# A change to a kernel

A Trainium2 kernel in raw Bass. Each change is traced through the code before it is run; then its result is given, and at the end why.

## The inputs

From the reference program:

~~~python
kernel_name = 'mk_xattn_ffn_d1_seqx_r8_817af8'
~~~

The reference program's inputs, by name, type and shape:

~~~text
x: float32 [8, 256, 128]
ctx_1024: float32 [8, 256, 128]
L0_xattn_Wi_w: float32 [8, 384]
L0_xattn_Wi_b: float32 [8]
L0_xattn_Wf_w: float32 [8, 384]
L0_xattn_Wf_b: float32 [8]
L0_xattn_gn_w: float32 [128]
L0_xattn_gn_b: float32 [128]
L0_ffn_router_w: float32 [128, 8]
L0_ffn_w1: float32 [8, 128, 128]
L0_ffn_w2: float32 [8, 128, 128]
L0_ffn_shared_gate_up: float32 [128, 256]
L0_ffn_shared_down: float32 [128, 128]
L0_ffn_shared_gate_w: float32 [128, 1]
~~~

## The kernel

This version passes the check below. Parts that the changes do not touch are left out, as marked.

~~~python
import numpy as np
from contextlib import ExitStack
import concourse.bass as bass
from concourse import mybir
B, S, D = 8, 256, 128
H, HD = 8, 16
E = 8
P = 128
C = 64
NT = B * S // P
TPB = S // P
NC = S // C
VW = HD + 1
HW = H * VW
GRP = 4
NG = NT // GRP
FIRST = (0, 2)
COUNT = (2, 6)
ROW0 = (0, 64)
BH = ROW0[1] + COUNT[1] * H
SLOTS = BH // H
LOGS = 8
QB = 4
W1P = 5
EPS = 1e-5
NEG = -1e30
NP = 3
KG = H * NP
KM = KG + NP
KE = KM + C
KR = 96
NF = B // 2
NS = E + 1
NH = E + 2
WIDE = 2 * S
K_ID = 0
K_IOTA = K_ID + P
K_ONE = K_IOTA + E
K_HALF = K_ONE + 1
K_MASK = K_HALF + TPB * H
K_COLS = K_MASK + HW
def xattn_moe(nc, x_d, ctx_d, wi_d, wf_d, bi_d, bf_d, gnw_d, gnb_d, router_d, gate_d, w1_d, w2_d, gu_d,
# ... lines 43 to 45 left out
    ALU, ACT, AX = mybir.AluOpType, mybir.ActivationFunctionType, mybir.AxisListType
    ctx = ExitStack()
    with ctx:
        def sb(name, shape, dt=f32):
            return ctx.enter_context(nc.sbuf_tensor(name, shape, dt))
        def sem(name):
            return ctx.enter_context(nc.semaphore(name))
# ... lines 53 to 94 left out
        T_EM, T_WQ, T_WK = 0, 2, 4
# ... lines 96 to 101 left out
        mr = sb("mr", [P, 2, H, S], bf16)
        qblk = sb("qblk", [P, QB, 2, H, S], f16)
        dd = sb("dd", [P, 2, TPB, H, C])
        ct = sb("ct", [P, 2, TPB, H, C])
# ... lines 106 to 117 left out
        newt = sb("newt", [P, TPB * H])
        yw = sb("yw", [P, 2, TPB, D])
        x2 = sb("x2", [P, NT, D])
        xg = x2
        st2 = sb("st2", [P, NT, 6])
        mv2 = sb("mv2", [P, NT, 2])
        ve2 = sb("ve2", [P, NT])
        nm2 = sb("nm2", [P, NT])
        rs2 = sb("rs2", [P, NT])
        sh2 = sb("sh2", [P, NT])
        xn = q
        xnT2 = sb("xnT2", [P, 2, 2, WIDE], f16)
        lg = sb("lg", [P, GRP, NS])
        top = sb("top", [P, GRP, 8])
        tix = sb("tix", [P, GRP, 8], u32)
        lm = sb("lm", [P, GRP, NS])
        ex = sb("ex", [P, GRP, NS])
        eq1 = sb("eq1", [P, GRP, E])
        eq2 = sb("eq2", [P, GRP, E])
        sden = sb("sden", [P, GRP, 2])
        rden = sb("rden", [P, GRP, 2])
        comb = sb("comb", [P, 2, GRP, NS])
        hh = sb("hh", [P, NS, WIDE])
        ob = xs
        ident = const[:, K_ID:K_ID + P]
        iota = const[:, K_IOTA:K_IOTA + E]
        mask = const[:, K_MASK:K_MASK + HW]
        one = const[:, K_ONE:K_ONE + 1]
        neghalf = const[:, K_HALF:K_HALF + TPB * H]
        bank = [ctx.enter_context(nc.psum_tensor(f"bank{i}", [P, 512], f32)) for i in range(8)]
        pS, pP, pC, pX = bank[0], bank[1], bank[2], bank[3]
        pO, pH = bank[4:6], bank[6:8]
        pD = (pS, pP)
        QBANK = (pH[0], pO[0], pH[0], pO[0])
        CBANK = (pH[1], pO[1], pH[1], pO[1])
        ROWS = (pP, pO[0])
        FACT = (pC, pO[1])
        consts_in, gatew_in, bias_in, gn_in, ffn_in = sem("consts_in"), sem("gatew_in"), sem("bias_in"), \
            sem("gn_in"), sem("ffn_in")
        x_in = [sem(f"x_in{g}") for g in range(NG)]
        ctx_in = [sem(f"ctx_in{g}") for g in range(NG)]
        m_in, q_in = sem("m_in"), [sem(f"q_in{i}") for i in range(B // 2)]
        outer_in, w1_in, out_done = sem("outer_in"), sem("w1_in"), sem("out_done")
        g_in = [sem(f"g_in{b}") for b in range(B)]
        zeros_set, zeros_late, ones_set = sem("zeros_set"), sem("zeros_late"), sem("ones_set")
        stats1_ready, var1_ready, rstd1_ready = sem("stats1_ready"), sem("var1_ready"), sem("rstd1_ready")
        shift1_ready = [sem(f"shift1_ready{g}") for g in range(NG)]
        q_ready = [sem(f"q_ready{g}") for g in range(NG)]
        qT_done, kT_done, qT_hi, kT_hi, qT_lo, kT_lo = (sem(n) for n in (
            "qT_done", "kT_done", "qT_hi", "kT_hi", "qT_lo", "kT_lo"))
        qT_copied = sem("qT_copied")
        wgT_done, wgT_copied, wg_split = sem("wgT_done"), sem("wgT_copied"), sem("wg_split")
        gates_done, gtok_ready, gateT_done = sem("gates_done"), sem("gtok_ready"), sem("gateT_done")
        abs_ready, exp_ready, ln_ready, forget_ready = sem("abs_ready"), sem("exp_ready"), sem("ln_ready"), \
            sem("forget_ready")
        csum_ready, gg_ready, m_ready, negR_ready, md_ready = sem("csum_ready"), sem("gg_ready"), sem("m_ready"), \
            sem("negR_ready"), sem("md_ready")
        fac_ready, em_ready = sem("fac_ready"), sem("em_ready")
        gplanes_ready, mplanes_ready, pairs_done = sem("gplanes_ready"), sem("mplanes_ready"), sem("pairs_done")
        tokT_done, tok_ready = sem("tokT_done"), sem("tok_ready")
        w1_hi, w1_lo, wr_split = sem("w1_hi"), sem("w1_lo"), sem("wr_split")
        dve_chain, pool_chain = sem("dve_chain"), sem("pool_chain")
        cen_ready, vcen_done, vx_ready, kw_ready, decay_ready = sem("cen_ready"), sem("vcen_done"), sem("vx_ready"), sem("kw_ready"), \
            sem("decay_ready")
        scores_done, ct_ready = sem("scores_done"), sem("ct_ready")
        state_done, cst_ready, intra_done, inter_done = sem("state_done"), sem("cst_ready"), sem("intra_done"), \
            sem("inter_done")
        ti_ready, y_ready, den_ready, sq_ready, ve_ready = sem("ti_ready"), sem("y_ready"), sem("den_ready"), \
            sem("sq_ready"), sem("ve_ready")
        yw_ready, rstd_ready, xg_ready, x2_ready = sem("yw_ready"), sem("rstd_ready"), sem("xg_ready"), \
            sem("x2_ready")
        log_ready, rough_ready, root_ready = sem("log_ready"), sem("rough_ready"), sem("root_ready")
        ve2_ready, rstd2_ready, shift2_ready, xn_ready = sem("ve2_ready"), sem("rstd2_ready"), \
            sem("shift2_ready"), sem("xn_ready")
        xnT_done, xnT_hi, xnT_lo = sem("xnT_done"), sem("xnT_hi"), sem("xnT_lo")
        logits_done, lg_ready, lm_ready, ex_ready = sem("logits_done"), sem("lg_ready"), sem("lm_ready"), \
            sem("ex_ready")
        chosen_ready, comb_ready = sem("chosen_ready"), sem("comb_ready")
        down_half, acc_half = sem("down_half"), sem("acc_half")
        hid_done, silu_ready, up_ready, down_done, acc_ready = sem("hid_done"), sem("silu_ready"), \
            sem("up_ready"), sem("down_done"), sem("acc_ready")
        x_v = x_d.rearrange("b (t p) d -> p (b t) d", p=P)
        c_v = ctx_d.rearrange("b (t p) d -> p (b t) d", p=P)
        o_v = out_d.rearrange("b (t p) d -> p (b t) d", p=P)
        block = ctx.enter_context(nc.Block())
        def rows_of(hf):
            return slice(ROW0[hf], ROW0[hf] + COUNT[hf] * H)
        def batches_of(hf):
            return slice(FIRST[hf], FIRST[hf] + COUNT[hf])
        def slots_of(hf):
            return slice(ROW0[hf] // H, ROW0[hf] // H + COUNT[hf])
        def part(b):
            return 1 if b >= FIRST[1] else 0
        def batch_rows(b):
            a = ROW0[part(b)] + (b - FIRST[part(b)]) * H
            return slice(a, a + H)
        def wait_root(eng, b):
            if b < LOGS:
                eng.wait_ge(root_ready, b + 1)
            else:
                eng.wait_ge(rstd_ready, b - LOGS + 1)
        def tiles_of(g):
            return slice(g * GRP, (g + 1) * GRP)
        def tokens_of(g):
            return slice(g * GRP * P, (g + 1) * GRP * P)
        @block.sync
        def _(sp):
            def load_x(g):
                sp.dma_start(xs[:, tiles_of(g), :], x_v[:, tiles_of(g), :]).then_inc(x_in[g], 16)
            def load_ctx(g):
                sp.dma_start(cx[:, tiles_of(g), :], c_v[:, tiles_of(g), :]).then_inc(ctx_in[g], 16)
            def q_planes(i, part):
                if i % 2:
                    sp.wait_ge(zeros_late, QB - 1)
                else:
                    sp.wait_ge(zeros_set, 1)
                    sp.wait_ge(zeros_late, 1)
                sp.wait_ge(qT_hi, i + 1)
                sp.wait_ge(qT_lo, i + 1)
                if i >= 2:
                    sp.wait_ge(scores_done, TPB * (2 * i - 2))
                k = 2 * i % QB
                for h in range(part * H // 2, (part + 1) * H // 2):
                    r = slice(h * HD, (h + 1) * HD)
                    sp.dma_start(qblk[r, k:k + 2, :, h, :],
                                 qT2[r, 2 * i:2 * i + 2])\
                        .then_inc(q_in[i], 16)
            def m_plane(i, p):
                sp.wait_ge(mplanes_ready, NP * part(2 * i) + p + 1)
                r = slice(batch_rows(2 * i).start, batch_rows(2 * i + 1).stop)
                sp.dma_start(mr[KG + p:KG + p + 1, 0:2], pm[r, p]).then_inc(m_in, 16)
            def g_rows(b):
                sp.wait_ge(outer_in, 48)
                sp.wait_ge(gplanes_ready, part(b) + 1)
                sp.dma_start(gl[0:KG, b * S:(b + 1) * S],
                             pg[batch_rows(b)].rearrange("h p s -> h (p s)")).then_inc(g_in[b], 16)
            def m_rows(i):
                sp.wait_ge(outer_in, 48)
                if i:
                    sp.wait_ge(pairs_done, TPB * 2 * i)
                m_plane(i, 0)
                m_plane(i, 1)
            def m_row(i):
                m_plane(i, 2)
            def load_outer():
                sp.dma_start(gl[0:KR, :].bitcast(u16), gl_d).then_inc(outer_in, 16)
                for k in range(2):
                    sp.dma_start(mr[0:KR, k].rearrange("k h s -> k (h s)").bitcast(u16), mr_d).then_inc(outer_in, 16)
            def load_norm():
                sp.dma_start(gnw[:, :], gnw_d).then_inc(gn_in, 16)
                sp.dma_start(gnb[:, :], gnb_d).then_inc(gn_in, 16)
            def load_up():
                sp.dma_start(w1[:, 0:E, :], w1_d.rearrange("e d f -> d e f")).then_inc(w1_in, 16)
                sp.dma_start(w1[:, E:E + 2, :], gu_d.rearrange("d (g f) -> d g f", g=2)).then_inc(w1_in, 16)
            def load_down():
                sp.dma_start(wr[:, 0:E], router_d).then_inc(ffn_in, 16)
                sp.dma_start(wr[:, E:E + 1], gate_d).then_inc(ffn_in, 16)
                sp.dma_start(w2[:, 0:E, :], w2_d.rearrange("e f d -> f e d")).then_inc(ffn_in, 16)
                sp.dma_start(w2[:, E, :], down_d).then_inc(ffn_in, 16)
            def store(f):
                if f == NF - 1:
                    sp.wait_ge(acc_half, 1)
                    sp.dma_start(o_v[:, f * GRP:f * GRP + TPB, :], ob[:, f * GRP:f * GRP + TPB]).then_inc(out_done, 16)
                else:
                    sp.wait_ge(acc_ready, NS * (f + 1))
                    sp.dma_start(o_v[:, tiles_of(f), :], ob[:, tiles_of(f)]).then_inc(out_done, 16)
            load_x(0)
            load_ctx(0)
            load_x(1)
            load_ctx(1)
            load_x(2)
            load_ctx(2)
            load_x(3)
            load_ctx(3)
            sp.dma_start(bi[:, :], bi_d).then_inc(bias_in, 16)
            sp.dma_start(bf[:, :], bf_d).then_inc(bias_in, 16)
            load_outer()
            load_norm()
            q_planes(0, 0)
            q_planes(0, 1)
            load_down()
            load_up()
            g_rows(0)
            m_rows(0)
            g_rows(1)
            m_row(0)
            q_planes(1, 0)
            q_planes(1, 1)
            m_rows(1)
            m_row(1)
            g_rows(2)
            g_rows(3)
            g_rows(4)
            g_rows(5)
            g_rows(6)
            g_rows(7)
            q_planes(2, 0)
            q_planes(2, 1)
            m_rows(2)
            m_row(2)
            q_planes(3, 0)
            q_planes(3, 1)
            m_rows(3)
            m_row(3)
            store(0)
            store(1)
            store(2)
            store(3)
            sp.wait_ge(out_done, 16 * (NF + 1))
        @block.gpsimd
        def _(pool):
            G = nc.gpsimd
            chain = [0]
            def link(ins):
                chain[0] += 1
                ins.then_inc(pool_chain, 1)
                pool.wait_ge(pool_chain, chain[0])
            def root(g):
                s = tiles_of(g)
                pool.wait_ge(consts_in, 16)
                pool.wait_ge(var1_ready, g + 1)
                G.tensor_tensor(rs1[:, s], ve1[:, s], neghalf[:, 0:GRP], ALU.pow).then_inc(rstd1_ready, 1)
            def shift(g):
                s = tiles_of(g)
                pool.wait_ge(rstd1_ready, g + 1)
                G.tensor_tensor(sh1[:, s], nm1[:, s], rs1[:, s], ALU.mult).then_inc(shift1_ready[g], 1)
            def g_planes(hf):
                r = rows_of(hf)
                link(G.memset(settled[:, :], 0.0))
                pool.wait_ge(gg_ready, hf + 1)
                link(G.tensor_copy(pg[r, 0], gg[r, :]))
                link(G.tensor_tensor(gres[r, :], gg[r, :], pg[r, 0], ALU.subtract))
                link(G.tensor_copy(pg[r, 1], gres[r, :]))
                G.tensor_tensor(pg[r, 2], gres[r, :], pg[r, 1], ALU.subtract).then_inc(gplanes_ready, 1)
                pool.wait_ge(gplanes_ready, hf + 1)
            def weighted_values(b):
                k = b % 2
                pool.wait_ge(vx_ready, b * TPB // GRP + 1)
                pool.wait_ge(tok_ready, part(b) + 1)
                if b >= 2:
                    pool.wait_ge(state_done, b - 1)
                for v in range(4):
                    a = b * TPB + (1 if v == 3 else 0)
                    G.tensor_tensor(
                        kw[:, k, v, :, 0:HD], vx[:, a, :, 0:HD],
                        tok[:, T_WK + v, b, :].rearrange("p (h o) -> p h o", o=1).to_broadcast([P, H, HD]),
                        ALU.mult)
                G.tensor_copy(kw[:, k, :, :, HD], tok[:, T_WK:T_WK + 4, b, :]).then_inc(kw_ready, 1)
            def residual_bias(b):
                pool.wait_ge(gn_in, 32)
                pool.wait_ge(x_in[b * TPB // GRP], 16)
                for t in range(b * TPB, (b + 1) * TPB):
                    ins = G.tensor_tensor(xg[:, t], xs[:, t], gnb[:, :], ALU.add)
                ins.then_inc(xg_ready, 1)
            def times_weight(b):
                k = b % 2
                pool.wait_ge(gn_in, 32)
                pool.wait_ge(y_ready, b + 1)
                if b >= 2:
                    pool.wait_ge(x2_ready, b - 1)
                G.tensor_tensor(yw[:, k].rearrange("p t (h d) -> p t h d", h=H), y[:, k, :, :, 0:HD],
                                gnw[:, :].rearrange("p (o h d) -> p o h d", o=1, h=H)
                                .to_broadcast([P, TPB, H, HD]), ALU.mult).then_inc(yw_ready, 1)
            def head_root(b):
                pool.wait_ge(ve_ready, b + 1)
                if b >= 2:
                    pool.wait_ge(x2_ready, b - 1)
                G.tensor_tensor(rstd[:, b % 2], ve[:, b % 2], neghalf, ALU.pow).then_inc(rstd_ready, 1)
            def residual(b):
                k = b % 2
                pool.wait_ge(yw_ready, b + 1)
                wait_root(pool, b)
                yh = yw[:, k].rearrange("p t (h d) -> p (t h) d", h=H)
                link(G.tensor_tensor(yh, yh, rstd[:, k].rearrange("p (m o) -> p m o", o=1)
                                     .to_broadcast([P, TPB * H, HD]), ALU.mult))
                pool.wait_ge(xg_ready, b + 1)
                s = slice(b * TPB, (b + 1) * TPB)
                G.tensor_tensor(x2[:, s], yw[:, k], xg[:, s], ALU.add).then_inc(x2_ready, 1)
            def token_root(b):
                s = slice(b * TPB, (b + 1) * TPB)
                pool.wait_ge(ve2_ready, b + 1)
                G.tensor_tensor(rs2[:, s], ve2[:, s], neghalf[:, 0:TPB], ALU.pow).then_inc(rstd2_ready, 1)
            def token_shift(b):
                s = slice(b * TPB, (b + 1) * TPB)
                pool.wait_ge(rstd2_ready, b + 1)
                G.tensor_tensor(sh2[:, s], nm2[:, s], rs2[:, s], ALU.mult).then_inc(shift2_ready, 1)
            def w1_low(i):
                n = NH // W1P
                pool.wait_ge(w1_hi, 1)
                G.tensor_tensor(w12[:, 1, i * n:(i + 1) * n], w1[:, i * n:(i + 1) * n],
                                w12[:, 0, i * n:(i + 1) * n], ALU.subtract).then_inc(w1_lo, 1)
            def clear_planes(k):
                G.memset(qblk[:, k].rearrange("p a h s -> p (a h s)").bitcast(f32), 0.0).then_inc(zeros_late, 1)
            G.memset(vx[:, :, :, HD:VW], 1.0).then_inc(ones_set, 1)
            G.memset(wk[:, :, :], 0.0).then_inc(ones_set, 1)
            G.memset(wq[:, 0:C], 0.0).then_inc(ones_set, 1)
            G.memset(ti[0:C, 0, :, :], 0.0).then_inc(ones_set, 1)
            G.memset(gtok[:, :, :, COUNT[0]:ROW0[1] // H], 0.0).then_inc(ones_set, 1)
            clear_planes(1)
            root(0)
            shift(0)
            root(1)
            root(2)
            shift(2)
            clear_planes(2)
            clear_planes(3)
            root(3)
            g_planes(0)
            weighted_values(0)
            weighted_values(1)
            g_planes(1)
            residual_bias(0)
            w1_low(0)
            weighted_values(2)
            weighted_values(3)
            times_weight(0)
            residual_bias(1)
            w1_low(1)
            w1_low(2)
            w1_low(3)
            w1_low(4)
            residual(0)
            weighted_values(4)
            times_weight(1)
            token_root(0)
            residual(1)
            times_weight(2)
            weighted_values(5)
            token_root(1)
            token_shift(0)
            token_shift(1)
            residual_bias(2)
            residual(2)
            times_weight(3)
            weighted_values(6)
            token_root(2)
            token_shift(2)
            weighted_values(7)
            residual_bias(3)
            residual(3)
            times_weight(4)
            residual_bias(4)
            residual_bias(5)
            token_root(3)
            token_shift(3)
            residual_bias(6)
            residual_bias(7)
            residual(4)
            token_root(4)
            token_shift(4)
            times_weight(5)
            residual(5)
            times_weight(6)
            token_root(5)
            token_shift(5)
            times_weight(7)
            residual(6)
            residual(7)
            token_root(6)
            token_shift(6)
            token_root(7)
            token_shift(7)
        @block.scalar
        def _(act):
            A = nc.scalar
            def exp_table():
                A.preload_act_table_set("natural_log_exp_and_others")
            def silu_table():
                A.preload_act_table_set("silu_and_others")
            def normalise(g):
                act.wait_ge(shift1_ready[g], 1)
                for t in range(g * GRP, (g + 1) * GRP):
                    ins = A.activation(q[:, t], xs[:, t], ACT.Identity, bias=sh1[:, t:t + 1],
                                       scale=rs1[:, t:t + 1])
                ins.then_inc(q_ready[g], 1)
            def ctx_high(g):
                act.wait_ge(kT_done, g + 1)
                A.copy(kT2[:, 0, tokens_of(g)], CBANK[g][:, :]).then_inc(kT_hi, 1)
            def centred(g):
                act.wait_ge(vcen_done, g + 1)
                A.copy(vx[:, tiles_of(g), :, 0:HD].rearrange("p t h d -> p (t h) d"),
                       CBANK[g][:, :].rearrange("p (m d) -> p m d", d=HD)).then_inc(vx_ready, 1)
            def q_high(g):
                act.wait_ge(qT_done, g + 1)
                A.copy(qT2[:, 2 * g:2 * g + 2, 0, :],
                       QBANK[g][:, :].rearrange("p (b s) -> p b s", b=2)).then_inc(qT_hi, 1)
            def q_copy(g):
                act.wait_ge(qT_lo, g + 1)
                A.copy(qT[:, tokens_of(g)], QBANK[g][:, :]).then_inc(qT_copied, 1)
            def magnitude(hf):
                r = rows_of(hf)
                act.wait_ge(bias_in, 32)
                act.wait_ge(gateT_done, hf + 1)
                A.activation(absf[r, :], ROWS[hf][r, S:2 * S], ACT.Abs, bias=bf[r, :]).then_inc(abs_ready, 1)
            def softplus(hf):
                r = rows_of(hf)
                act.wait_ge(abs_ready, hf + 1)
                A.activation(ef[r, :], absf[r, :], ACT.Exp, scale=-1.0).then_inc(exp_ready, 1)
                act.wait_ge(exp_ready, hf + 1)
                A.activation(lf[r, :], ef[r, :], ACT.Ln, bias=one[r, :]).then_inc(ln_ready, 1)
            def factors(hf):
                r = rows_of(hf)
                act.wait_ge(ones_set, 4)
                act.wait_ge(negR_ready, hf + 1)
                for n in range(NC - 1):
                    A.activation(wk[r, n, 0:(n + 1) * C], gg[r, 0:(n + 1) * C], ACT.Exp,
                                 bias=negR[r, n:n + 1])
                    ins = A.activation(wq[r, (n + 1) * C:(n + 2) * C], mm[r, (n + 1) * C:(n + 2) * C],
                                       ACT.Exp, bias=mm[r, (n + 1) * C - 1:(n + 1) * C], scale=-1.0)
                ins.then_inc(fac_ready, 1)
            def floor_factor(hf):
                r = rows_of(hf)
                act.wait_ge(md_ready, hf + 1)
                A.activation(em[r, :], md[r, :], ACT.Exp, scale=-1.0).then_inc(em_ready, 1)
            def decay(b, t):
                act.wait_ge(pairs_done, TPB * b + t + 1)
                if b >= 2:
                    act.wait_ge(ct_ready, TPB * (b - 2) + t + 1)
                A.activation(dd[:, b % 2, t].rearrange("p h i -> p (h i)"), pD[t][:, :], ACT.Exp)\
                    .then_inc(decay_ready, 1)
            def square(b):
                act.wait_ge(y_ready, b + 1)
                if b >= 2:
                    act.wait_ge(ve_ready, b - 1)
                A.activation(sq[:, b % 2], y[:, b % 2, :, :, 0:HD].rearrange("p t h d -> p (t h) d"),
                             ACT.Square).then_inc(sq_ready, 1)
            def head_log(b):
                act.wait_ge(ve_ready, b + 1)
                if b >= 2:
                    act.wait_ge(rough_ready, b - 1)
                A.activation(lnv[:, b % 2], ve[:, b % 2], ACT.Ln).then_inc(log_ready, 1)
            def head_exp(b):
                act.wait_ge(log_ready, b + 1)
                if b >= 2:
                    act.wait_ge(root_ready, b - 1)
                A.activation(rough[:, b % 2], lnv[:, b % 2], ACT.Exp, scale=-0.5).then_inc(rough_ready, 1)
            def normalise_again(b):
                act.wait_ge(shift2_ready, b + 1)
                for t in range(b * TPB, (b + 1) * TPB):
                    ins = A.activation(xn[:, t], x2[:, t], ACT.Identity, bias=sh2[:, t:t + 1],
                                       scale=rs2[:, t:t + 1])
                ins.then_inc(xn_ready, 1)
            def w1_high():
                act.wait_ge(w1_in, 32)
                A.copy(w12[:, 0], w1[:, :, :]).then_inc(w1_hi, 1)
            def xn_high(f):
                act.wait_ge(xnT_done, f + 1)
                if f >= 2:
                    act.wait_ge(hid_done, NH * (f - 1))
                A.copy(xnT2[:, f % 2, 0], pX[:, :]).then_inc(xnT_hi, 1)
            def router_exp(f):
                act.wait_ge(lm_ready, f + 1)
                A.activation(ex[:, :], lm[:, :], ACT.Exp).then_inc(ex_ready, 1)
            def silu(f, e):
                act.wait_ge(hid_done, NH * f + e + 1)
                if f >= 1:
                    act.wait_ge(down_done, NS * (f - 1) + e + 1)
                A.activation(hh[:, e], pH[e % 2][:, :], ACT.Silu).then_inc(silu_ready, 1)
            act.dma_start(const[:, :], const_d).then_inc(consts_in, 16)
            act.dma_start(wg[0:H, :], wi_d).then_inc(gatew_in, 16)
            act.dma_start(wg[H:2 * H, :], wf_d).then_inc(gatew_in, 16)
            exp_table()
            ctx_high(0)
            normalise(0)
            ctx_high(1)
            centred(0)
            q_high(0)
            ctx_high(2)
            q_copy(0)
            centred(1)
            normalise(2)
            q_high(1)
            ctx_high(3)
            magnitude(0)
            q_copy(1)
            softplus(0)
            q_high(2)
            centred(2)
            centred(3)
            q_high(3)
            q_copy(2)
            factors(0)
            q_copy(3)
            floor_factor(0)
            magnitude(1)
            softplus(1)
            decay(0, 0)
            decay(0, 1)
            factors(1)
            decay(1, 0)
            decay(1, 1)
            floor_factor(1)
            w1_high()
            square(0)
            head_log(0)
            decay(2, 0)
            head_exp(0)
            square(1)
            decay(2, 1)
            head_log(1)
            head_exp(1)
            decay(3, 0)
            square(2)
            decay(3, 1)
            head_log(2)
            head_exp(2)
            normalise_again(0)
            normalise_again(1)
            square(3)
            decay(4, 0)
            decay(4, 1)
            head_log(3)
            decay(5, 0)
            head_exp(3)
            xn_high(0)
            decay(5, 1)
            normalise_again(2)
            router_exp(0)
            decay(6, 0)
            silu_table()
# ... lines 638 to 714 left out
        def _(pe):
            PAIR = ((0, 0), (1, 0), (0, 1))
            scored, paired, paired_late, summing = [0], [-1], [-1], [0]
            def turn_weights():
                pe.wait_ge(gatew_in, 32)
                for i in range(3):
                    ins = pe.transpose(pC[:, i * 16:(i + 1) * 16], wg[:, i * D:(i + 1) * D],
                                       ident[0:2 * H, 0:2 * H])
                ins.then_inc(wgT_done, 1)
            def turn_ctx(g):
                pe.wait_ge(ctx_in[g], 16)
                if g >= 2:
                    pe.wait_ge(vx_ready, g - 1)
                for t in range(GRP):
                    ins = pe.transpose(CBANK[g][:, t * P:(t + 1) * P], cx[:, g * GRP + t], ident)
                ins.then_inc(kT_done, 1)
            def centre(g):
                pe.wait_ge(cen_ready, 1)
                pe.wait_ge(kT_lo, g + 1)
                for t in range(GRP):
                    for u in range(2):
                        ins = pe.matmul(CBANK[g][:, t * P:(t + 1) * P],
                                        kT2[:, u, (g * GRP + t) * P:(g * GRP + t + 1) * P], cen[:, :],
                                        start=(u == 0), stop=(u == 1))
                ins.then_inc(vcen_done, 1)
            def turn_q(g):
                pe.wait_ge(q_ready[g], 1)
                if g >= 2:
                    pe.wait_ge(qT_copied, g - 1)
                for t in range(GRP):
                    ins = pe.transpose(QBANK[g][:, t * P:(t + 1) * P], q[:, g * GRP + t, :], ident)
                ins.then_inc(qT_done, 1)
            def gates(hf, g):
                pe.wait_ge(wg_split, 1)
                pe.wait_ge(qT_lo, g + 1)
                pe.wait_ge(kT_lo, g + 1)
                if hf:
                    pe.wait_ge(gtok_ready, 1)
                for t in range(g * GRP, (g + 1) * GRP):
                    c = (t - FIRST[hf] * TPB) * 2 * H
                    s = slice(t * P, (t + 1) * P)
                    h = slice(t % TPB * P, (t % TPB + 1) * P)
                    for j in range(2):
                        for i, (u, v) in enumerate(PAIR):
                            src = kT2[:, u, s] if j else qT2[:, t // TPB, u, h]
                            ins = pe.matmul(pX[:, c:c + 2 * H], src, wg2[:, v, j],
                                            start=(i + j == 0), stop=(i == 2 and j == 1))
                ins.then_inc(gates_done, 1)
            def turn_gates(hf):
                pe.wait_ge(gtok_ready, hf + 1)
                if hf:
                    pe.wait_ge(ones_set, 5)
                    pe.wait_ge(qT_copied, NG)
                for i in range(2):
                    for t in range(TPB):
                        ins = pe.transpose(ROWS[hf][0:rows_of(hf).stop, (i * TPB + t) * P:(i * TPB + t + 1) * P],
                                           gtok[:, i, t, 0:slots_of(hf).stop].rearrange("p b h -> p (b h)"),
                                           ident)
                ins.then_inc(gateT_done, 1)
# ... lines 774 to 810 left out
            def scores(b, t):
# ... lines 812 to 818 left out
                for i, (u, v) in enumerate(PAIR):
                    for half in range(2):
                        n = TPB * t + half
                        a = b * S + n * C
                        ins = pe.matmul(pS[half * C:(half + 1) * C, :], kT2[:, u, a:a + C],
                                        qblk[:, b % QB, v, :, n * C:(n + 1) * C],
                                        start=(i == 0), stop=(i == 2))
                ins.then_inc(scores_done, 1)
# ... lines 827 to 847 left out
            def intra(b, t):
                k = b % 2
                pe.wait_ge(ct_ready, TPB * b + t + 1)
                if t == 0:
                    pe.wait_ge(vx_ready, b * TPB // GRP + 1)
                    pe.wait_ge(ones_set, 4)
                    pe.wait_ge(decay_ready, TPB * paired_late[0] + 2)
                    if b >= 1:
# ... lines 856 to 863 left out
            def xn_turn(f):
                pe.wait_ge(xn_ready, 2 * (f + 1))
                if f == 0:
                    pe.wait_ge(gtok_ready, 2)
                else:
                    pe.wait_ge(lg_ready, f)
                for t in range(GRP):
                    ins = pe.transpose(pX[:, t * P:(t + 1) * P], xn[:, f * GRP + t], ident)
                ins.then_inc(xnT_done, 1)
            def logits(f):
                pe.wait_ge(wr_split, 1)
                pe.wait_ge(xnT_lo, f + 1)
                for t in range(GRP):
                    s = slice(t * P, (t + 1) * P)
                    for i, (u, v) in enumerate(PAIR):
                        ins = pe.matmul(pX[:, t * NS:(t + 1) * NS], xnT2[:, f % 2, u, s], wr2[:, v],
                                        start=(i == 0), stop=(i == 2))
                ins.then_inc(logits_done, 1)
# ... lines 882 to 890 left out
                    pe.wait_ge(silu_ready, NS * f)
                else:
                    pe.wait_ge(up_ready, f)
                for i, (u, v) in enumerate(PAIR):
                    ins = pe.matmul(pH[e % 2][:, :], w12[:, u, e], xnT2[:, f % 2, v],
                                    start=(i == 0), stop=(i == 2))
                ins.then_inc(hid_done, 1)
            def down(f, e):
                n = NS * f + e
                if e < E:
                    pe.wait_ge(silu_ready, n + 1)
                else:
                    pe.wait_ge(up_ready, f + 1)
                if n >= 2:
                    pe.wait_ge(acc_ready, n - 1)
                elif n == 0:
                    pe.wait_ge(ffn_in, 16 * 4)
                    pe.wait_ge(gg_ready, 2)
                else:
                    pe.wait_ge(tok_ready, 2)
                if n < NF * NS - 1:
                    for t in range(GRP):
                        ins = pe.matmul(pO[n % 2][:, t * P:(t + 1) * P], hh[:, e, t * P:(t + 1) * P], w2[:, e],
                                        start=True, stop=True)
                    ins.then_inc(down_done, 1)
                else:
                    pe.wait_ge(ct_ready, TPB * B)
                    for t in range(TPB):
                        ins = pe.matmul(pO[n % 2][:, t * P:(t + 1) * P], hh[:, e, t * P:(t + 1) * P], w2[:, e],
                                        start=True, stop=True)
                    ins.then_inc(down_half, 1)
                    for t in range(TPB, GRP):
                        ins = pe.matmul(pS[:, t * P:(t + 1) * P], hh[:, e, t * P:(t + 1) * P], w2[:, e],
                                        start=True, stop=True)
                    ins.then_inc(down_done, 1)
            pe.wait_ge(consts_in, 16)
            turn_ctx(0)
            turn_weights()
            turn_ctx(1)
            centre(0)
            turn_q(0)
            turn_ctx(2)
            centre(1)
            gates(0, 0)
            turn_q(1)
            turn_ctx(3)
            turn_gates(0)
            turn_q(2)
            gates(1, 1)
            centre(2)
            centre(3)
            turn_q(3)
            gates(1, 2)
            gates(1, 3)
            turn_gates(1)
            turn_factors(0)
            pairs(0, 0)
            pairs(0, 1)
            states(0)
            pairs(1, 0)
            pairs(1, 1)
            inter(0)
            scores(0, 0)
            turn_factors(1)
            states(1)
            scores(0, 1)
            intra(0, 0)
            scores(1, 0)
            intra(0, 1)
            scores(1, 1)
            inter(1)
            intra(1, 0)
            pairs(2, 0)
            intra(1, 1)
            scores(2, 0)
            states(2)
            pairs(2, 1)
            scores(2, 1)
            intra(2, 0)
            inter(2)
            pairs(3, 0)
            intra(2, 1)
            scores(3, 0)
            states(3)
            pairs(3, 1)
            scores(3, 1)
            intra(3, 0)
            inter(3)
            intra(3, 1)
            pairs(4, 0)
            states(4)
# ... lines 982 to 1096 left out
        def _(dve):
            V = nc.vector
            chain = [0]
            def step(ins):
                chain[0] += 1
                ins.then_inc(dve_chain, 1)
            def settle():
                dve.wait_ge(dve_chain, chain[0])
            def link(ins):
                step(ins)
                settle()
            def over(ap, n):
                m = ap.shape[1]
                return ap.rearrange("p (m o) -> p m o", o=1).to_broadcast([ap.shape[0], m, n])
            def stats(g):
                dve.wait_ge(x_in[g], 16)
                for t in range(g * GRP, (g + 1) * GRP):
                    ins = V.bn_stats(st1[:, t], xs[:, t])
                ins.then_inc(stats1_ready, 1)
            def moments(g):
                dve.wait_ge(stats1_ready, g + 1)
                for t in range(g * GRP, (g + 1) * GRP):
                    step(V.bn_aggr(mv1[:, t], st1[:, t]))
                settle()
                s = tiles_of(g)
                V.tensor_scalar(nm1[:, s], mv1[:, s, 0], -1.0, None, ALU.mult)
                V.tensor_scalar(ve1[:, s], mv1[:, s, 1], EPS, None, ALU.add).then_inc(var1_ready, 1)
            def split_gate_weights():
                dve.wait_ge(wgT_done, 1)
                V.tensor_copy(wgT[:, :, :].rearrange("p i g -> p (i g)"), pC[:, 0:48]).then_inc(wgT_copied, 1)
                dve.wait_ge(wgT_copied, 1)
                step(V.tensor_copy(wgs[:, 0], wgT[:, 0]))
                link(V.tensor_tensor(wgs[:, 1], wgT[:, 1], wgT[:, 2], ALU.add))
                link(V.tensor_copy(wg2[:, 0], wgs[:, :, :]))
                V.tensor_tensor(wg2[:, 1], wgs[:, :, :], wg2[:, 0], ALU.subtract).then_inc(wg_split, 1)
            def ctx_low(g):
                dve.wait_ge(kT_hi, g + 1)
                V.tensor_tensor(kT2[:, 1, tokens_of(g)], CBANK[g][:, :], kT2[:, 0, tokens_of(g)], ALU.subtract)\
                    .then_inc(kT_lo, 1)
            def q_low(g):
                dve.wait_ge(qT_hi, g + 1)
                V.tensor_tensor(qT2[:, 2 * g:2 * g + 2, 1, :], QBANK[g][:, :].rearrange("p (b s) -> p b s", b=2),
                                qT2[:, 2 * g:2 * g + 2, 0, :], ALU.subtract)\
                    .then_inc(qT_lo, 1)
            def normalise(g):
                dve.wait_ge(rstd1_ready, g + 1)
                for t in range(g * GRP, (g + 1) * GRP):
                    ins = V.tensor_scalar(q[:, t], xs[:, t], mv1[:, t, 0:1], rs1[:, t:t + 1], ALU.subtract, ALU.mult)
                ins.then_inc(q_ready[g], 1)
            def centring():
                dve.wait_ge(consts_in, 16)
                V.scalar_tensor_tensor(cen[:, :].rearrange("p (h d) -> p h d", h=H),
                                       mask.rearrange("p (h v) -> p h v", h=H)[:, :, 0:HD], -(HD ** -0.5),
                                       ident.rearrange("p (h d) -> p h d", h=H), ALU.mult, ALU.add)\
                    .then_inc(cen_ready, 1)
            def gate_tokens(hf):
                dve.wait_ge(gates_done, NG if hf else 1)
                n = COUNT[hf]
                src = pX[:, 0:2 * H * n * TPB].rearrange("p (b t g h) -> p b t g h", b=n, t=TPB, g=2)
                for i in range(2):
                    for t in range(TPB):
                        ins = V.tensor_copy(gtok[:, i, t, slots_of(hf)], src[:, :, t, i, :])
                ins.then_inc(gtok_ready, 1)
            def forget(hf):
                r = rows_of(hf)
                dve.wait_ge(bias_in, 32)
                dve.wait_ge(gateT_done, hf + 1)
                dve.wait_ge(abs_ready, hf + 1)
                V.tensor_scalar(mf[r, :], ROWS[hf][r, S:2 * S], bf[r, :], 0.0, ALU.add, ALU.min)\
                    .then_inc(forget_ready, 1)
            def cumulate(hf):
                r = rows_of(hf)
                dve.wait_ge(forget_ready, hf + 1)
                dve.wait_ge(ln_ready, hf + 1)
                V.tensor_tensor_scan(csum[r, :], mf[r, :], lf[r, :], 0.0, ALU.add, ALU.subtract)\
                    .then_inc(csum_ready, 1)
            def log_gate(hf):
                r = rows_of(hf)
                dve.wait_ge(csum_ready, hf + 1)
                V.scalar_tensor_tensor(gg[r, :], ROWS[hf][r, 0:S], bi[r, :], csum[r, :], ALU.add, ALU.subtract)\
                    .then_inc(gg_ready, 1)
            def running_max(hf):
                r = rows_of(hf)
                dve.wait_ge(gg_ready, hf + 1)
                V.tensor_tensor_scan(mm[r, :], gg[r, :], gg[r, :], -3e38, ALU.max, ALU.max)\
                    .then_inc(m_ready, 1)
                dve.wait_ge(m_ready, hf + 1)
                V.tensor_scalar(negR[r, :], mm[r, C - 1::C], -1.0, None, ALU.mult).then_inc(negR_ready, 1)
            def m_high(hf):
                r = rows_of(hf)
                dve.wait_ge(m_ready, hf + 1)
                V.tensor_scalar(pm[r, 0], mm[r, :], -1.0, None, ALU.mult).then_inc(mplanes_ready, 1)
                dve.wait_ge(mplanes_ready, NP * hf + 1)
                link(V.scalar_tensor_tensor(mres[r, :], mm[r, :], -1.0, pm[r, 0], ALU.mult, ALU.subtract))
                V.tensor_copy(pm[r, 1], mres[r, :]).then_inc(mplanes_ready, 1)
            def m_low(hf):
                r = rows_of(hf)
                dve.wait_ge(mplanes_ready, NP * hf + 2)
                V.tensor_tensor(pm[r, 2], mres[r, :], pm[r, 1], ALU.subtract).then_inc(mplanes_ready, 1)
            def max_of_decay(hf):
                r = rows_of(hf)
                dve.wait_ge(m_ready, hf + 1)
                V.tensor_tensor(md[r, :], csum[r, :], mm[r, :], ALU.add).then_inc(md_ready, 1)
            def token_factors(hf):
                dve.wait_ge(tokT_done, hf + 1)
                V.tensor_copy(tok[:, :, batches_of(hf)].rearrange("p i b h -> p i (b h)"),
                              FACT[hf][:, 0:8 * COUNT[hf] * H].rearrange("p (i r) -> p i r", i=8))\
                    .then_inc(tok_ready, 1)
            def weigh_scores(b, t):
                k = b % 2
                dve.wait_ge(decay_ready, TPB * b + t + 1)
                dve.wait_ge(scores_done, TPB * b + t + 1)
                if b >= 2:
                    dve.wait_ge(intra_done, TPB * (b - 2) + t + 1)
                V.scalar_tensor_tensor(ct[:, k, t].rearrange("p h i -> p (h i)"), pS[:, :],
                                       HD ** -0.5, dd[:, k, t].rearrange("p h i -> p (h i)"),
                                       ALU.mult, ALU.mult).then_inc(ct_ready, 1)
            def masked_states(b):
                dve.wait_ge(state_done, b + 1)
                if b >= 2:
                    dve.wait_ge(inter_done, b - 1)
                V.tensor_tensor(cst[:, b % 2].rearrange("p n h v -> p n (h v)"),
                                pC[:, 0:3 * HW].rearrange("p (n m) -> p n m", n=3),
                                mask.rearrange("p (o m) -> p o m", o=1).to_broadcast([P, 3, HW]),
                                ALU.mult).then_inc(cst_ready, 1)
            def between(b):
                dve.wait_ge(tok_ready, part(b) + 1)
                dve.wait_ge(inter_done, b + 1)
                if b:
                    dve.wait_ge(y_ready, b)
                V.tensor_tensor(ti[C:P, 0], pC[C:P, 0:HW].rearrange("p (h v) -> p h v", h=H),
                                over(tok[C:P, T_WQ, b, :], VW), ALU.mult)
                V.tensor_tensor(ti[:, 1], pC[:, HW:2 * HW].rearrange("p (h v) -> p h v", h=H),
                                over(tok[:, T_WQ + 1, b, :], VW), ALU.mult).then_inc(ti_ready, 1)
            def sums(b):
# ... lines 1232 to 1234 left out
                if b == 0:
                    dve.wait_ge(ones_set, 4)
                if b >= 2:
                    dve.wait_ge(yw_ready, b - 1)
# ... lines 1239 to 1290 left out
            def split_router():
                dve.wait_ge(ffn_in, 16 * 4)
                link(V.tensor_copy(wr2[:, 0], wr[:, :]))
                V.tensor_tensor(wr2[:, 1], wr[:, :], wr2[:, 0], ALU.subtract).then_inc(wr_split, 1)
            def xn_low(f):
                dve.wait_ge(xnT_hi, f + 1)
                V.tensor_tensor(xnT2[:, f % 2, 1], pX[:, :], xnT2[:, f % 2, 0], ALU.subtract)\
                    .then_inc(xnT_lo, 1)
            def take_logits(f):
                dve.wait_ge(logits_done, f + 1)
                if f:
                    dve.wait_ge(chosen_ready, f)
                V.tensor_copy(lg[:, :].rearrange("p t e -> p (t e)"), pX[:, 0:GRP * NS]).then_inc(lg_ready, 1)
# ... lines 1304 to 1314 left out
            def route_chosen(f):
# ... lines 1316 to 1320 left out
                settle()
                it = iota.rearrange("p (o e) -> p o e", o=1).to_broadcast([P, GRP, E])
                step(V.tensor_tensor(eq1[:, :], it, over(tix[:, :, 0], E), ALU.is_equal))
                link(V.tensor_tensor(eq2[:, :], it, over(tix[:, :, 1], E), ALU.is_equal))
# ... lines 1325 to 1331 left out
                step(V.tensor_scalar(sden[:, :, 1], ex[:, :, E], 1.0, None, ALU.add))
                dve.wait_ge(chosen_ready, f + 1)
                step(V.tensor_tensor(eq1[:, :], eq1[:, :], ex[:, :, 0:E], ALU.mult))
                settle()
                link(V.reciprocal(rden[:, :], sden[:, :]))
                step(V.tensor_tensor(comb[:, k, :, 0:E], eq1[:, :], over(rden[:, :, 0], E), ALU.mult))
                V.tensor_copy(comb[:, k, :, E], rden[:, :, 1]).then_inc(comb_ready, 1)
            def gate_up(f):
                dve.wait_ge(silu_ready, NS * (f + 1))
                dve.wait_ge(hid_done, NH * (f + 1))
                V.tensor_tensor(hh[:, E], pH[1][:, :], hh[:, E], ALU.mult).then_inc(up_ready, 1)
            def accumulate(f, e):
                n = NS * f + e
                last = n == NF * NS - 1
                if e == 0:
                    dve.wait_ge(comb_ready, f + 1)
                else:
                    dve.wait_ge(acc_ready, n)
                if last:
                    dve.wait_ge(down_half, 1)
                else:
                    dve.wait_ge(down_done, n + 1)
                for t in range(GRP):
                    a = f * GRP + t
                    if last and t == TPB:
                        ins.then_inc(acc_half, 1)
                        dve.wait_ge(down_done, n + 1)
                    src = pS if last and t >= TPB else pO[n % 2]
                    ins = V.scalar_tensor_tensor(ob[:, a], src[:, t * P:(t + 1) * P],
                                                 comb[:, f % 2, t, e:e + 1], (ob if e else x2)[:, a],
                                                 ALU.mult, ALU.add)
                ins.then_inc(acc_ready, 1)
            V.memset(qblk[:, 0].rearrange("p a h s -> p (a h s)").bitcast(f32), 0.0).then_inc(zeros_set, 1)
            centring()
            stats(0)
            moments(0)
            stats(1)
            split_gate_weights()
            ctx_low(0)
            stats(2)
            moments(1)
            moments(2)
            ctx_low(1)
            q_low(0)
            normalise(1)
            ctx_low(2)
            stats(3)
            gate_tokens(0)
            moments(3)
            q_low(1)
            ctx_low(3)
            forget(0)
            normalise(3)
            cumulate(0)
            q_low(2)
            log_gate(0)
            running_max(0)
            q_low(3)
            m_high(0)
            gate_tokens(1)
            max_of_decay(0)
            m_low(0)
            forget(1)
            token_factors(0)
            cumulate(1)
            split_router()
            log_gate(1)
            running_max(1)
            m_high(1)
            masked_states(0)
            max_of_decay(1)
            m_low(1)
            between(0)
            weigh_scores(0, 0)
            token_factors(1)
            masked_states(1)
            weigh_scores(0, 1)
            weigh_scores(1, 0)
            sums(0)
            denominator(0)
            weigh_scores(1, 1)
            variance(0)
            between(1)
            refine_root(0)
            sums(1)
            weigh_scores(2, 0)
            denominator(1)
            masked_states(2)
            variance(1)
            weigh_scores(2, 1)
            token_stats(0)
            between(2)
            refine_root(1)
            sums(2)
            denominator(2)
            weigh_scores(3, 0)
            variance(2)
            masked_states(3)
            token_stats(1)
            weigh_scores(3, 1)
            refine_root(2)
            between(3)
            sums(3)
            denominator(3)
            masked_states(4)
            variance(3)
            token_stats(2)
            between(4)
# ... lines 1440 to 1535 left out
def constants():
# ... lines 1537 to 1541 left out
    for h in range(H):
        c[h * HD:(h + 1) * HD, K_MASK + h * VW:K_MASK + (h + 1) * VW] = HD ** -0.5
    one = 0x3F80
    gl = np.zeros((KR, B * S), np.uint16)
    gl[KG:KM] = one
    gl[KM:KE] = one * (np.arange(B * S)[None, :] % C == np.arange(C)[:, None])
    mr = np.zeros((KR, H, S), np.uint16)
    for h in range(H):
        mr[h * NP:(h + 1) * NP, h] = one
    neg = np.float32(NEG).view(np.uint32) >> 16
    mr[KM:KE] = (neg * (np.arange(S)[None, :] % C < np.arange(C)[:, None]))[:, None, :]
    return c, gl, mr.reshape(KR, H * S)
def kernel(**inputs):
# ... lines 1555 to 1561 left out
    named = [("x", a["x"]), ("ctx", a["ctx_1024"]), ("wi", a["L0_xattn_Wi_w"]), ("wf", a["L0_xattn_Wf_w"]),
             ("bi", _np.tile(a["L0_xattn_Wi_b"], SLOTS).reshape(BH, 1)),
             ("bf", _np.tile(a["L0_xattn_Wf_b"], SLOTS).reshape(BH, 1)),
             ("gnw", _np.tile(a["L0_xattn_gn_w"], (P, 1))), ("gnb", _np.tile(a["L0_xattn_gn_b"], (P, 1))),
# ... lines 1566 to 1569 left out
    for name, v in named:
        arrays[f"in_{name}"] = v
        args.append(nc.dram_tensor(f"in_{name}", v.shape, _mybir.dt.from_np(v.dtype),
                                   kind="ExternalInput").ap())
    args.append(nc.dram_tensor("out_0", (B, S, D), _mybir.dt.float32, kind="ExternalOutput").ap())
# ... lines 1575 to 1578 left out
~~~

## The check

Each version is built for the chip and then run in the instruction-level simulator with its race detector on. The run must end, and the outputs must be finite and agree with the reference within bounds. A version can fail by a data race, a semaphore race, a deadlock, NaN or inf, wrong values, a read of memory that it has not written, or a refusal by the build. The simulator fills memory that was never written with NaN and refuses most reads of bytes that still belong to an earlier tile.

## Change 1, to the kernel above

~~~diff
--- before.py
+++ after.py
@@ -159,7 +159,8 @@
         m_in, q_in = sem("m_in"), [sem(f"q_in{i}") for i in range(B // 2)]
         outer_in, w1_in, out_done = sem("outer_in"), sem("w1_in"), sem("out_done")
         g_in = [sem(f"g_in{b}") for b in range(B)]
-        zeros_set, zeros_late, ones_set = sem("zeros_set"), sem("zeros_late"), sem("ones_set")
+        zeros_set, zeros_late, zeros_last, ones_set = sem("zeros_set"), sem("zeros_late"), sem("zeros_last"), \
+            sem("ones_set")
         stats1_ready, var1_ready, rstd1_ready = sem("stats1_ready"), sem("var1_ready"), sem("rstd1_ready")
         shift1_ready = [sem(f"shift1_ready{g}") for g in range(NG)]
         q_ready = [sem(f"q_ready{g}") for g in range(NG)]
@@ -228,7 +229,8 @@
                 sp.dma_start(cx[:, tiles_of(g), :], c_v[:, tiles_of(g), :]).then_inc(ctx_in[g], 16)
             def q_planes(i, part):
                 if i % 2:
-                    sp.wait_ge(zeros_late, QB - 1)
+                    sp.wait_ge(zeros_late, 2)
+                    sp.wait_ge(zeros_last, 1)
                 else:
                     sp.wait_ge(zeros_set, 1)
                     sp.wait_ge(zeros_late, 1)
@@ -295,12 +297,12 @@
             load_norm()
             q_planes(0, 0)
             q_planes(0, 1)
+            m_rows(0)
+            m_row(0)
+            g_rows(0)
+            g_rows(1)
+            load_up()
             load_down()
-            load_up()
-            g_rows(0)
-            m_rows(0)
-            g_rows(1)
-            m_row(0)
             q_planes(1, 0)
             q_planes(1, 1)
             m_rows(1)
@@ -414,13 +416,12 @@
             G.memset(ti[0:C, 0, :, :], 0.0).then_inc(ones_set, 1)
             G.memset(gtok[:, :, :, COUNT[0]:ROW0[1] // H], 0.0).then_inc(ones_set, 1)
             clear_planes(1)
+            clear_planes(2)
             root(0)
             shift(0)
             root(1)
             root(2)
             shift(2)
-            clear_planes(2)
-            clear_planes(3)
             root(3)
             g_planes(0)
             weighted_values(0)
@@ -480,6 +481,10 @@
         @block.scalar
         def _(act):
             A = nc.scalar
+            def clear_last_planes():
+                act.wait_ge(consts_in, 16)
+                A.activation(qblk[:, QB - 1].rearrange("p a h s -> p (a h s)").bitcast(f32),
+                             one.to_broadcast([P, 2 * H * S // 2]), ACT.Copy, scale=0.0).then_inc(zeros_last, 1)
             def exp_table():
                 A.preload_act_table_set("natural_log_exp_and_others")
             def silu_table():
@@ -577,6 +582,7 @@
             act.dma_start(wg[0:H, :], wi_d).then_inc(gatew_in, 16)
             act.dma_start(wg[H:2 * H, :], wf_d).then_inc(gatew_in, 16)
             exp_table()
+            clear_last_planes()
             ctx_high(0)
             normalise(0)
             ctx_high(1)
@@ -586,11 +592,11 @@
             q_copy(0)
             centred(1)
             normalise(2)
+            magnitude(0)
+            softplus(0)
             q_high(1)
             ctx_high(3)
-            magnitude(0)
             q_copy(1)
-            softplus(0)
             q_high(2)
             centred(2)
             centred(3)
@@ -932,9 +938,9 @@
             turn_ctx(2)
             centre(1)
             gates(0, 0)
+            turn_gates(0)
             turn_q(1)
             turn_ctx(3)
-            turn_gates(0)
             turn_q(2)
             gates(1, 1)
             centre(2)
@@ -1373,26 +1379,26 @@
             moments(2)
             ctx_low(1)
             q_low(0)
+            ctx_low(2)
+            gate_tokens(0)
             normalise(1)
-            ctx_low(2)
             stats(3)
-            gate_tokens(0)
             moments(3)
-            q_low(1)
-            ctx_low(3)
             forget(0)
-            normalise(3)
             cumulate(0)
-            q_low(2)
             log_gate(0)
             running_max(0)
+            q_low(1)
+            m_high(0)
+            ctx_low(3)
+            m_low(0)
+            max_of_decay(0)
+            normalise(3)
+            q_low(2)
             q_low(3)
-            m_high(0)
+            token_factors(0)
             gate_tokens(1)
-            max_of_decay(0)
-            m_low(0)
             forget(1)
-            token_factors(0)
             cumulate(1)
             split_router()
             log_gate(1)
~~~

### Trace

1. The diff, hunk by hunk.
 - Semaphores: `zeros_last` is added.
 - `q_planes`, odd i: `zeros_late` 3 becomes `zeros_late` 2 plus `zeros_last` 1.
 - SP: `m_rows(0)`, `m_row(0)` move ahead of `g_rows(0)`, `g_rows(1)`; `load_up` and `load_down` go after them.
 - Pool: `clear_planes(2)` moves up and `clear_planes(3)` goes.
 - ACT: `clear_last_planes` writes `qblk[:, 3]`; `magnitude(0)`, `softplus(0)` move before `q_high(1)`.
 - PE: `turn_gates(0)` (bank 1) moves before `turn_q(1)`.
 - DVE: `gate_tokens(0)`, `q_low`, `ctx_low`, `m_high`, `m_low`, `normalise` are reordered, and `token_factors(0)` now stands before `gate_tokens(1)`.

2. Is plane 3 cleared correctly? `qblk[:, 3]` holds 2·8·256 = 4096 f16, which is 2048 fp32 words, and `one.to_broadcast([P, 2 * H * S // 2])` gives 2048. ScalarE reads and writes SBUF; the Trainium skill's ScalarE page gives func(scale·in + bias), so a finite input times 0.0 gives 0, and it lists copy in every table set. `const` is written by the ACT queue's DMA, and `act.wait_ge(consts_in, 16)` covers the full completion count. The sizes and source agree.

3. Are all planes zero before the DMAs? i=0 uses planes 0 and 1: `zeros_set` 1 and `zeros_late` 1. i=1 uses planes 2 and 3: `zeros_late` 2 is `clear_planes(2)`, and `zeros_last` 1 is plane 3. i=2 returns to 0 and 1, i=3 to 2 and 3, each also with `scores_done`. The replaced threshold of 3 has no printed remaining user.

4. SP order. `m_plane(0, p)` needs `mplanes_ready` 1, 2, 3, from `m_high(0)` and `m_low(0)`. `g_rows(0)` needs `gplanes_ready` 1. Neither producer waits on `ffn_in` or `w1_in`; `split_router` and `w1_high` come later. The delayed loads do not form a cycle here.

5. Early gates. PE reaches `gates(0, 0)` after `turn_ctx(2)` (`vx_ready` 1) and `centre(1)` (`kT_lo` 2). DVE passes `ctx_low(1)`, `q_low(0)`, `ctx_low(2)` (`kT_hi` 3, from ACT's `ctx_high(2)`), then `gate_tokens(0)` makes `gtok_ready` 1. PE `turn_gates(0)` writes bank 1 and makes `gateT_done` 1. ACT `magnitude(0)` and `softplus(0)` follow `normalise(2)`, whose `shift1_ready[2]` needs `moments(2)`, already issued earlier on DVE. DVE `forget(0)` and `cumulate(0)` then get `abs_ready` 1 and `ln_ready` 1. This stretch progresses.

6. The middle. `q_low(1)` needs `qT_hi` 2, from ACT's `q_high(1)` after `turn_q(1)`, whose `q_ready[1]` comes from `normalise(1)`, earlier on DVE. `ctx_low(3)` needs `turn_ctx(3)`, with `vx_ready` 2 from `centred(1)`. `m_low(0)` waits for `mplanes_ready` 2, set by `m_high(0)`. `normalise(3)` needs `rstd1_ready` 4; `moments(3)` precedes it. `q_low(2)` and `q_low(3)` get their high halves through `turn_q(2)` and `turn_q(3)`. DVE reaches the line after `q_low(3)`.

7. Can `token_factors(0)` start there? It opens with `dve.wait_ge(tokT_done, hf + 1)`, that is `tokT_done` ≥ 1. The body of `turn_factors` is left out. Every PE function called before `turn_gates(1)` is printed, though, and none of them increments `tokT_done`; nor does any printed body on another engine that could run by this point. PE order is `gates(1, 3)`, `turn_gates(1)`, `turn_factors(0)`.

8. Can PE pass `turn_gates(1)`? It opens with `pe.wait_ge(gtok_ready, hf + 1)`, so `gtok_ready` ≥ 2. The only increments are the last copies of `gate_tokens(0)` and `gate_tokens(1)`. The first gives 1. The second stands directly behind `token_factors(0)` on DVE. Before the change `gate_tokens(1)` came first, so PE could go on to `turn_factors(0)`.

9. The circle: DVE holds at `tokT_done` ≥ 1 with value 0, and PE holds at `gtok_ready` ≥ 2 with value 1. Each waits for an instruction behind the other's wait. ACT later stops at `magnitude(1)` on `gateT_done` 2, and cannot release either.

10. Does anything fail earlier? Bank 1 is read by ACT, then by DVE after `abs_ready`, and its next writer `pairs` lies behind the block. `gates(1, 1)` overwrites bank 3 only after `gtok_ready` 1. `turn_q(2)` reuses bank 6 after `qT_copied` 1. No race appears on the printed lines before the stop.

11. Forecast: a deadlock between PE and DVE on every schedule, independent of timing. The new ACT clear and the split zero semaphore look sound and do not alter that.

Verdict before the run: it deadlocks (chance of passing: 2 in 100).

### Result

The version deadlocked.

~~~text
DeadlockException: Deadlock detected!
simulate(): machine quiescent with 20 timeline(s) still parked — deadlock:
  core 0 I-1027: parked on SemWait { wait: SyncWait { sync_type: semaphore, id: 155, ant_name: Some("gtok_ready"), wait_mode: sem_ge_imm, wait_value: Some(2), wait_reg: None }, receive_overhead_ns: 12 }
  core 0 I-120: parked on SemWait { wait: SyncWait { sync_type: semaphore, id: 170, ant_name: Some("pairs_done"), wait_mode: sem_ge_imm, wait_value: Some(4), wait_reg: None }, receive_overhead_ns: 0 }
  core 0 I-2262: parked on SemWait { wait: SyncWait { sync_type: semaphore, id: 171, ant_name: Some("tokT_done"), wait_mode: sem_ge_imm, wait_value: Some(1), wait_reg: None }, receive_overhead_ns: 7 }
  core 0 I-243: parked on SemWait { wait: SyncWait { sync_type: semaphore, id: 172, ant_name: Some("tok_ready"), wait_mode: sem_ge_imm, wait_value: Some(1), wait_reg: None }, receive_overhead_ns: 35 }
[cut]
~~~

## Trying a fix

Steps 7 to 9 already found this fault. The message's `tokT_done` 1 is DVE's wait in `token_factors(0)`, and `gtok_ready` 2 is PE's in `turn_gates(1)`. A repair must issue `gate_tokens(1)` first; restoring the place after `forget(1)` also keeps the kernel's former DVE order.

~~~diff
--- before.py
+++ after.py
@@ -1397,7 +1397,7 @@
             q_low(2)
             q_low(3)
-            token_factors(0)
             gate_tokens(1)
             forget(1)
+            token_factors(0)
             cumulate(1)
             split_router()
~~~

`gate_tokens(1)` now needs only `gates_done` 4, so `gtok_ready` reaches 2 and PE passes `turn_gates(1)`. `forget(1)` needs `gateT_done` 2 and ACT's `magnitude(1)`, whose predecessors rest on `running_max(0)` and `max_of_decay(0)`, both earlier on DVE. The former relative order of these three calls returns. The remaining risk is a race that the stop hid, from the moved gates, the SP order or ACT's new clear; the printed waits show none. Chance of passing: 88 in 100.

The patched version passed the check.

The run, not made on a chip, confirms that the reordered calls end without a reported fault; no other hunk was tested alone. The patch cures the circle, giving up only the earlier place of `token_factors(0)`. "A repair must issue `gate_tokens(1)` first" is too strong: `turn_factors(0)` ahead of `turn_gates(1)` on PE likely breaks it too. "former DVE order" holds for these three calls: `max_of_decay(0)` and `m_low(0)` stay moved.

## Why change 1 failed

An in-order queue that stops at a wait issues nothing behind it, so two queues block for ever when the only increment that each needs from the other stands behind the other's wait. That PE and DVE meet this rule follows from the printed order of calls: every function that can run before the two waits is printed, and none of them supplies the missing increments.

A chip would hang too: the semaphore values follow from the code, and the Trainium skill's page on hangs names an unsatisfiable set of waits as a cause. This was not run on a chip.

The trace in hindsight. The forecast was right, and steps 7 to 9 decided it. Step 7 did not need the body of `turn_factors`, which is left out: no printed function called before the two waits increments `tokT_done`. That `turn_factors(0)` makes the increment is inferred by elimination, and the run agrees. Step 10's search for races covered printed lines only, and so did the try's; for the left-out lines only the simulator's pass speaks. The patched version keeps the Scalar clear, `zeros_last` and the SP order, so its pass is in line with steps 2 to 4 in the simulator, though it tests none of those hunks alone and settles nothing about them on a chip.

To carry over. When calls are reordered on one engine's queue, take each wait that now stands ahead of an increment it used to follow, and follow its producer's queue back: if any call ahead of that producer needs, directly or through other queues, an increment now behind that wait, the queues block for ever.
